# A change to a kernel

A Trainium2 kernel in raw Bass. Each change is traced through the code before it is run; then its result is given, and at the end why.

## The inputs

The reference program's inputs, by name, type and shape:

~~~text
L0_attn_Z_in: float32 [4, 256, 256]
L0_attn_A_l: float32 [32, 32]
L0_attn_r_l: float32 [1]
L0_attn_B_l: float32 [32, 32]
L0_attn_C_l: float32 [32, 32]
L0_ffn_rn_pre1: float32 [256]
L0_ffn_rn_pre2: float32 [256]
L0_ffn_rn_post1: float32 [256]
L0_ffn_rn_post2: float32 [256]
L0_ffn_rn_post: float32 [256]
L0_ffn_w_gate: float32 [256, 1024]
L0_ffn_w_up: float32 [256, 1024]
L0_ffn_w_down: float32 [1024, 256]
L0_ffn_router_w: float32 [256, 8]
L0_ffn_router_scale: float32 [256]
L0_ffn_per_expert_scale: float32 [8]
L0_ffn_we_gate: float32 [8, 256, 128]
L0_ffn_we_up: float32 [8, 256, 128]
L0_ffn_we_down: float32 [8, 128, 256]
L1_attn_w_dkv: float32 [128, 256]
L1_attn_w_q: float32 [256, 256]
L1_attn_w_uk: float32 [256, 128]
L1_attn_w_uv: float32 [256, 128]
L1_attn_w_o: float32 [256, 256]
L1_ffn_wg: float32 [256, 8]
L1_ffn_w1: float32 [8, 128, 256]
L1_ffn_w2: float32 [8, 256, 128]
~~~

## The kernel

This version passes the check below. Parts that the changes do not touch are left out, as marked.

~~~python
from collections import namedtuple
from contextlib import ExitStack
import concourse.bass as bass
from concourse import mybir
F32 = mybir.dt.float32
F32R = mybir.dt.float32r
U32 = mybir.dt.uint32
ALU = mybir.AluOpType
ACT = mybir.ActivationFunctionType
AX = mybir.AxisListType
P = 128
D = 256
TOKENS = 1024
TILES = TOKENS // P
BT = 4
BLK = BT * P
KC = D // P
E = 8
J0 = 8
U0 = J0 + E
U1 = E
LN_EPS = 1e-5
RMS_EPS = 1e-6
ROOT = float(D) ** -0.5
SA = 32
HEADS = 16
HD = D // HEADS
# ... lines 28 to 34 stand in the diff
TOP0 = 2
Z_RING = 3
BASE_OUT = 6
STAGES = ["ffn0", "attn0", "ffn0", "ffn1", "attn1", "ffn1"]
NORMS = [(0, 0), (0, 1), (1, 0), (2, 0), (1, 1), (2, 1), (3, 0), (3, 1), (4, 0), (4, 1), (5, 0), (5, 1)]
HOSTED = (1, 2)
BY_ACT = 7
WA = 2 * D + 2 * P + D + D + 2 * D
W_Q, W_C, W_K, W_V, W_O = 0, 2 * D, 3 * D, 4 * D, 5 * D
PAIRS = HEADS // 2
PAIR = 2 * HD
K_ROWS = 3 * PAIR
ONE_COL = K_ROWS + 4
GROUP = 4
TURN = 7
SUM = 14
OUT_STEPS = (28, 30, 33, 35, 37, 39)
V_STEPS = (25, 41)
LN_STEPS = (57, 61)
Z_STEP = 66
HALF = PAIRS // 2
SLOTS = 16
STACKED = 16 * 9
HALVES = SLOTS // HALF
Stage = namedtuple("Stage", "s kind p gap k before after d0 d1")
FAR = 3.0e38
NA = 3
N_SETUP = 6
def program(nc, x_in, w0, w1, wr, pre, posts, att0, r0, ident_in, cap_in, iota_in, wa, rows_in, bias_in, split_out, z_rows, y_rows,
            out,
            stages=STAGES):
    with ExitStack() as ctx:
# ... lines 67 to 70 left out
        ps = ctx.enter_context(nc.psum_tensor("ps", [P, 8, 512], F32))
# ... lines 72 to 92 left out
        ah = sb("ah", [P, NA, BLK], F32R)
        al = sb("al", [P, NA, BLK], F32R)
# ... lines 95 to 162 left out
        kh, kl = ah, al
# ... lines 164 to 172 left out
        oth, otl = [[t[:, i, :].rearrange("p (t c q) -> p t c q", t=2, c=KC) for t, i in ((a, 2), (a, 2), (a, 2), (q, 0))]
                    for a, q in ((ah, qh), (al, ql))]
# ... lines 175 to 251 left out
        zph_s = sem("slot_z_hi")
# ... lines 253 to 312 left out
        f0, norms = blocks["ffn0"], len(NORMS)
# ... lines 314 to 318 left out
        def zt_count(p):
            return sum(1 for st in plan for b in range(2) if norm(st, b) <= p)
        def norm(st, b):
            return st.p + b * st.gap
        def last_norm(p):
            return max(i for i in range(p) if NORMS[i][1] == NORMS[p][1])
        def x_count(fb):
            return [st.s for st in plan if st.kind == "ffn0" and st.k == fb // 2 * 2][0] + 1
        def hosted(fb):
            return fb - 1 if fb in HOSTED else None
        def pair(n):
            fb, v = divmod(n, U0)
            return fb > 0 and DENSE <= v < LAST
        def dense_unit(v):
            return v if v < DENSE else v - PAIRS0
        def pair_no(n):
            fb, v = divmod(n, U0)
            return PAIRS0 * (fb - 1) + v - DENSE
        def pair_tiles(n):
            return [t for t in (2 * (n % U0 - DENSE), 2 * (n % U0 - DENSE) + 1) if t < SLOT_TILES]
        def y_uses(n):
            return pair_no(n) // 2 + 1
        z_ring = stage[:, :, :].rearrange("p s d -> p (s d)").rearrange("p (r d) -> p r d", r=Z_RING)
        def z_pair(n):
            h, l = [w[:, BASE_OUT + n % 2, :].rearrange("p (c q) -> p c q", c=KC) for w in (w1_h, w1_l)]
            return h, l
        def z_slot(n):
            m = len(pair_tiles(n))
# ... lines 347 to 355 stand in the diff
            return dram[P * t[0]:P * (t[-1] + 1), :].rearrange("(t p) d -> p t d", p=P)
        FIN, HOST = 6, 9
        def units(st, b, kind):
            return {"ffn0": U0, "ffn1": U1}[kind] * ({"ffn0": st.d0, "ffn1": st.d1}[kind] + b * (st.kind == kind))
        def before(st, b):
            return st.kind if b else st.before
        attn1_p = [st.p for st in plan if st.kind == "attn1"][0]
        blocks_before_attn1 = [st.d1 for st in plan if st.kind == "attn1"][0] if "attn1" in stages else 0
        def prepare_at(st, b):
            return 5 if b == 0 and st.before != "ffn0" else 4
        last_ffn0 = max(st.s for st in plan if st.kind == "ffn0")
        WL = 4
        TK = 11
        PV_BANK = 5
        MISC_BANK, OUT_BANK = 6, 7
        def q_bank(b, m):
            return (3, 7 if b else 0)[m]
        def c_bank(b):
            return 2
        def k_bank(b, m):
            return ((1, MISC_BANK), (4, PV_BANK))[b][m]
        def v_bank(n):
            return OUT_BANK if n >= 2 else 2 + n
        def head(hd):
            return hd // 2 % SLOTS, hd % 2
        def pair_scores(gp):
            bank = ps[:, gp % 2, :]
# ... lines 383 to 388 left out
        def _(sp):
            def load_x(b):
                parts = 1 if b else 2
                for i in range(parts):
                    lo, hi = BT * b + BT * i // parts, BT * b + BT * (i + 1) // parts
                    sp.dma_start(x[:, lo:hi, :], x_in[P * lo:P * hi, :].rearrange("(t p) d -> p t d", p=P))\
                      .then_inc(x_in_s[2 * i + b], 16)
            def store(lo, hi):
                sp.dma_start(out[P * lo:P * hi, :].rearrange("(t p) d -> p t d", p=P), x[:, lo:hi, :]).then_inc(out_s, 16)
            def write(b, m, kind):
                hi, lo, hi_s, lo_s = ((qh, ql, qh_s, ql_s), (kh, kl, kh_s, kl_s))[kind]
                sp.wait_ge(hi_s, 2 * b + m + 1)
                sp.wait_ge(lo_s, 2 * b + m + 1)
                for i, src in enumerate((hi, lo)):
                    sp.dma_start(split_out[kind, i, b, P * m:P * (m + 1), :], src[:, m, :].bitcast(F32))\
                      .then_inc(written_s[kind][m], 16)
            def read(h):
# ... lines 406 to 416 left out
                for part, hl in enumerate((0, 0, 1)):
                    src = split_out[1, hl, b, rows, cols].rearrange("(a e r) q -> e r a q", e=2, r=HD)
                    for e in range(2):
                        r = PAIR * part + HD * e
                        sp.dma_start(ks[r:r + HD, slots, e, :].bitcast(F32), src[e]).then_inc(stack_s[i], 16)
            def load_weights(u):
                if u >= NST:
                    sp.wait_ge(w_lo, u - NST + 1)
                src, n = (w0[u], 3 * D) if u < U0 else (w1[u - U0], 2 * D)
                sp.dma_start(stage[:, u % NST, 0:n], src).then_inc(stage_s[u % NST], 16)
            def load_rows(n):
                q = pair_no(n)
                if n % U0 >= DENSE + Z_RING:
                    sp.wait_ge(ztp_ps, q - Z_RING + 1)
                sp.dma_start(z_slot(n), slot_rows(z_rows, n)).then_inc(zrow_s[q % Z_RING], 16)
            def store_rows(n):
                sp.wait_ge(y_s, pair_no(n) + 1)
                sp.dma_start(slot_rows(y_rows, n), y_slot(n)).then_inc(yrow_s[n % 2], 16)
            load_x(0)
            for u in range(U0):
                load_weights(u)
                if u == NST - 1:
                    load_x(1)
            sp.wait_ge(setup_rt, 1)
            sp.dma_start(z_rows.rearrange("(t p) d -> p t d", p=P),
                         tmp[:, 0:1, :].broadcast_to([P, SLOT_TILES, D])).then_inc(zero_in_s, 16)
            for fb in range(1, f0):
                later = [later_weights(fb, v) for v in range(DENSE)]
                later = [U0 + c for c in later if c is not None]
                if later:
                    sp.wait_ge(ztp_ps, PAIRS0 * (fb - 1))
                for u in later:
                    load_weights(u)
                sp.wait_ge(w_lo, later[-1] + 1 if later else U0)
                sp.wait_ge(scat_s, 16 * BT * TOP0 * fb)
                for i in range(Z_RING):
                    load_rows(U0 * fb + DENSE + i)
                for v in range(DENSE, LAST + 2):
                    if v + Z_RING < LAST:
                        load_rows(U0 * fb + v + Z_RING)
                    if v >= DENSE + 2:
# ... lines 458 to 465 stand in the diff
                sp.dma_start(wa_raw, wa).then_inc(wa_s, 16)
                sp.dma_start(bias[:, :], bias_in).then_inc(sel_in_s, 16)
                sp.dma_start(rows_raw, rows_in).then_inc(sel_in_s, 16)
                sp.wait_ge(pad_zero_s, 1)
                for part in range(3):
                    for e in range(2):
                        r = PAIR * part + HD * (1 - e)
                        sp.dma_start(ks[r:r + HD, :, e, :].bitcast(F32),
                                     pad[0:HD, 0:SEQ].bitcast(F32).rearrange("p (o q) -> p o q", o=1)
                                     .broadcast_to([HD, SLOTS, SEQ])).then_inc(zero_s, 16)
                sp.wait_ge(rows_s, 1)
                sp.dma_start(ks[K_ROWS:P, :, :, :].rearrange("p s e q -> p s (e q)").bitcast(F32),
                             pad[K_ROWS:P, :].bitcast(F32).rearrange("p (o q) -> p o q", o=1)
                             .broadcast_to([P - K_ROWS, SLOTS, 2 * SEQ])).then_inc(pad_s, 16)
                sp.wait_ge(zero_s, 6 * 16)
                for m, kind in ((0, 0), (1, 0), (0, 1), (1, 1)):
                    write(0, m, kind)
                for h in range(4):
                    read(h)
                for m, kind in ((0, 0), (0, 1), (1, 0), (1, 1)):
                    write(1, m, kind)
                for h in range(4, 8):
                    read(h)
            sp.wait_ge(x_s[0], len(stages))
            store(0, BT)
            sp.wait_ge(x_half_s, 1)
            store(BT, BT + 2)
# ... lines 493 to 496 left out
        def _(pool):
# ... lines 498 to 506 left out
            def ln_scale(p):
# ... lines 508 to 517 left out
                nc.gpsimd.tensor_scalar(zs_e[:, :], mv[:, :, 1], mul, add, ALU.mult, ALU.add).then_inc(zse_s, 1)
# ... lines 519 to 521 left out
                if p >= BY_ACT:
                    nc.gpsimd.tensor_scalar(mean_n[:, :], mv[:, :, 0], -1.0, None, ALU.mult).then_inc(mean_n_s, 1)
                nc.gpsimd.tensor_tensor(zs[:, :], zs_e[:, :], half[:, :], ALU.pow).then_inc(zs_s, 1)
                if p >= BY_ACT:
                    pool.wait_ge(mean_n_s, p - BY_ACT + 1)
                    pool.wait_ge(zs_s, p + 1)
                    nc.gpsimd.tensor_tensor(shift_z[:, :], mean_n[:, :], zs[:, :], ALU.mult).then_inc(shift_z_s, 1)
            def rms(i, squares, ready, fb, mul, add):
                pool.wait_ge(squares, fb + 1)
                nc.gpsimd.tensor_scalar(ssq_e[:, i, :], ssq[:, i, :], mul, add, ALU.mult, ALU.add).then_inc(rms_e_s, 1)
# ... lines 532 to 538 left out
            def hidden_lo(st, b):
                for c in range(U1):
                    n = U1 * (st.k + b) + c
                    slot = (U0 * f0 + n) % NA
# ... lines 543 to 547 left out
                    if n >= NA:
                        pool.wait_ge(down1_s, n - NA + 1)
                    nc.gpsimd.tensor_tensor(al[:, slot, :], act32[:, n % 2, :], ah[:, slot, :].bitcast(F32),
                                            ALU.subtract).then_inc(al1_s, 1)
                    if before(st, b) == "ffn0" and c == 2:
                        moe_rms(f0 - 1)
                        pool.wait_ge(comb_s, f0)
                    if before(st, b) == "ffn0" and c == 3:
                        sum_rms(f0 - 1)
# ... lines 557 to 601 left out
            for st in plan:
                for b in range(2):
                    if st.kind == "ffn1":
                        if before(st, b) == "ffn0":
                            gather_all(f0 - 1)
# ... lines 607 to 640 left out
        def _(pe):
            def split3(o, lh, ll, rh, rl, start, stop, **kw):
                pe.matmul(o, lh, rh, start=start, stop=False, **kw)
                pe.matmul(o, ll, rh, start=False, stop=False, **kw)
                return pe.matmul(o, lh, rl, start=False, stop=stop, **kw)
# ... lines 646 to 659 left out
            def logits_t(which, bank, first):
                if first:
                    pe.wait_ge(wr_split, 1)
                for kc in range(KC):
                    mm = split3(ps[:, bank, :], wr_h[:, which, kc, :], wr_l[:, which, kc, :],
# ... lines 665 to 671 left out
            def left_downs(st, b):
                if before(st, b) == "ffn0":
                    for i in (LAG, 1):
                        down0(units(st, b, "ffn0") - i)
                if before(st, b) == "ffn1":
                    for i in (LAG, 1):
# ... lines 678 to 689 left out
            def ups(n, g):
# ... lines 691 to 694 left out
                for kc in range(KC):
                    mm = split3(ps[:, 2 * (n % 2) + g, :], w0u_h[:, c, kc, g, :], w0u_l[:, c, kc, g, :],
# ... lines 697 to 702 left out
            def dense_block(st, b):
                for c in range(U0):
# ... lines 705 to 718 left out
                    if c >= LAG:
                        down0(c - LAG)
            def routed_block(st, b):
                fb = st.k + b
                a, host = hosted(fb), HOST
                for v in range(U0):
# ... lines 725 to 731 left out
                    if v == DENSE:
                        down0(n - LAG)
                        turn_rows(n + 1)
                        up_rows(n)
                    elif v == DENSE + 1:
                        down0(n - LAG)
                        turn_rows(n + 1)
                        turn_act(n - 1)
                        up_rows(n)
                    elif DENSE < v < LAST:
                        if v + 1 < LAST:
                            turn_rows(n + 1)
                        turn_act(n - 1)
                        up_rows(n)
                        down0(n - LAG)
                    elif v == LAST:
                        turn_act(n - 1)
                        ups(n, 0)
                        down0(n - LAG)
                        ups(n, 1)
                        down0(n - 1)
                    else:
                        ups(n, 0)
                        if v == 0:
                            pe.wait_ge(acc_s, E - 1)
                            if fb > 1:
                                pe.wait_ge(x_s[hosted(fb - 1)], 2)
                            logits(6, routed["ffn0", fb])
                        if v == 1:
                            ranks(fb)
# ... lines 762 to 768 stand in the diff
                    if v == DENSE - 1:
                        turn_rows(n + 1)
                    if a is not None and v == host:
                        attn0_mt(a, 0)
                        attn0_px(a)
                    if a is not None and v == host + 1:
                        attn0_mt(a, 1)
                        attn0_scores(a, 0)
                    if a is not None and v == host + 2:
                        attn0_scores(a, 1)
                        attn0_out(a, 0)
            def ranks(fb):
                pe.wait_ge(sel_s, fb)
                if fb == 1:
                    pe.wait_ge(setup_rt, 6)
                pe.matmul(ps[:, 7, 0:BT * E], tri[:, :], sel_b[:, :, :].rearrange("p t e -> p (t e)"), start=True, stop=False,
                          skip_group_check=True)
                for t in range(BT):
                    one = sel_b[:, t:t + 1, :]
                    if t + 1 < BT:
                        pe.matmul(ps[:, 7, (t + 1) * E:BT * E].rearrange("p (t e) -> p t e", e=E), ones[:, :],
                                  one.broadcast_to([P, BT - 1 - t, E]), start=False, stop=False, skip_group_check=True)
                    mm = pe.matmul(ps[:, 7, BT * E:(BT + 1) * E], ones[:, :], sel_b[:, t, :], start=False,
                                   stop=t + 1 == BT, skip_group_check=True)
                mm.then_inc(rank_ps, 1)
            held = {}
            def load_table(fb):
                pe.wait_ge(table_s, fb)
                held[fb] = nc.values_load_multi_w_load_instructions(
                    tile_e[0:1, 0:SLOT_TILES], engines=[mybir.EngineType.PE], min_val=0, max_val=E - 1,
                    skip_runtime_bounds_check_because="the table is clamped to the experts on the chip")[1]
            def turn_rows(n):
                q = pair_no(n)
                pe.wait_ge(zrow_s[q % Z_RING], 16 * (q // Z_RING + 1))
                if n % U0 == DENSE:
                    pe.wait_ge(prod_s, n - 1)
                else:
# ... lines 806 to 812 stand in the diff
                q, (hi, lo) = pair_no(n), z_pair(n)
                pe.wait_ge(zph_s, q + 1)
                pe.wait_ge(zpl_s, q + 1)
                pe.wait_ge(prod_s, n - 1 if n % U0 == DENSE else n)
# ... lines 817 to 823 stand in the diff
                pe.wait_ge(prod_s, n + 1)
                if n % U0 >= DENSE + 2:
# ... lines 826 to 832 stand in the diff
                q = pair_no(n)
                if n % U0 > DENSE:
# ... lines 835 to 841 stand in the diff
                fb, v = divmod(n, U0)
                pe.wait_ge(ah_s, n + 1)
                pe.wait_ge(al_s, n + 1)
                if pair(n):
                    down_rows(n)
                    return
                c = dense_unit(v) if fb else v
                if c == 0 and fb:
                    pe.wait_ge(acc_s, E)
                    pe.wait_ge(dn_s, fb)
                if c == J0 and "attn0" in stages:
                    pe.wait_ge(a0_set, 3)
                if c == J0:
                    pe.wait_ge(tk, TK * routed["ffn0", fb] + 1)
                if c == J0 + 1:
                    pe.wait_ge(dn_s, fb + 1)
                if c >= J0 + 2:
                    pe.wait_ge(acc_s, c - J0 - 1)
                base = 4 if c < J0 or (c - J0) % 2 else 6
                for t in range(BT):
                    o = ps[:, base + t // 2, (t % 2) * D:(t % 2 + 1) * D]
                    start = (c == 0 and t % 2 == 0) if c < J0 else True
                    mm = split3(o, ah[:, n % NA, t * P:(t + 1) * P], al[:, n % NA, t * P:(t + 1) * P],
                                w0d_h[:, c, :], w0d_l[:, c, :], start, c >= J0 - 1, skip_group_check=c < J0)
                mm.then_inc(down_s, 1)
            def ffn1(st):
                k = st.k
                for b in range(2):
                    for c in range(U1):
                        n, fb = U1 * (k + b) + c, k + b
                        last_out = before(st, b) == "attn1"
                        if c == 0:
# ... lines 874 to 878 left out
                            if before(st, b) == "ffn0":
                                pe.wait_ge(prod_s, U0 * f0)
                            if fb:
                                pe.wait_ge(tk, TK * routed["ffn1", fb - 1] + 1)
                            logits_t(1, 3, not f0)
# ... lines 884 to 894 left out
                        for kc in range(KC):
                            mm = split3(ps[:, n % 3, :], w1_h[:, c, kc * P:(kc + 1) * P], w1_l[:, c, kc * P:(kc + 1) * P],
# ... lines 897 to 900 left out
                        if c >= LAG:
                            down1(n - LAG)
            def down1(n):
                c, slot = n % U1, (U0 * f0 + n) % NA
                pe.wait_ge(al1_s, n + 1)
                if f0 or n >= 2:
                    pe.wait_ge(acc_s, E + n - 1)
                if n == 1:
                    pe.wait_ge(dn_s, f0)
                if "attn1" in stages and n == U1 * 2:
                    pe.wait_ge(yt_s, 8)
                for t in range(BT):
                    mm = split3(ps[:, 6 - 2 * (n % 2) + t // 2, (t % 2) * D:(t % 2 + 1) * D],
                                ah[:, slot, t * P:(t + 1) * P], al[:, slot, t * P:(t + 1) * P],
# ... lines 915 to 962 left out
            def project_q(b, m):
                if b and m == 0:
                    pe.wait_ge(v_s, 2)
                for kc in range(KC):
                    w = W_Q + kc * D + m * P
                    mm = split3(ps[:, q_bank(b, m), :], wa_h[:, w:w + P], wa_l[:, w:w + P], zh[:, kc, :], zl[:, kc, :],
                                kc == 0, kc == KC - 1)
                mm.then_inc(q_ps, 1)
            def project_c(b):
                if b:
                    pe.wait_ge(v_s, 1)
                for kc in range(KC):
                    w = W_C + kc * P
                    mm = split3(ps[:, c_bank(b), :], wa_h[:, w:w + P], wa_l[:, w:w + P], zh[:, kc, :], zl[:, kc, :],
                                kc == 0, kc == KC - 1)
                mm.then_inc(c_ps, 1)
            def project_k(b, m):
# ... lines 980 to 985 left out
                split3(ps[:, k_bank(b, m), :], wa_h[:, w:w + P], wa_l[:, w:w + P], ch[:, :], cl[:, :], True, True)\
                    .then_inc(k_ps, 1)
            def project_v(n):
# ... lines 989 to 996 left out
                for i in range(2):
                    t = 2 * (n % 2) + i
                    mm = split3(ps[:, v_bank(n), i * D:(i + 1) * D], ch[:, t * P:(t + 1) * P],
# ... lines 1000 to 1083 left out
            def out_project(n, t):
                pe.wait_ge(oth_s, 2 * n + t + 1)
                pe.wait_ge(otl_s, 2 * n + t + 1)
                for kc in range(KC):
                    w = W_O + kc * D
                    mm = split3(ps[:, out_bank(n, t), 0:D], oth[n][:, t, kc, :], otl[n][:, t, kc, :],
# ... lines 1090 to 1127 left out
            last = st._replace(before=st.kind, d0=f0, d1=blocks["ffn1"])
            left_downs(last, 0)
        @block.scalar
        def _(act):
            def weights_hi(u):
                act.wait_ge(stage_s[u % NST], 16 * (u // NST + 1))
                raw = stage[:, u % NST, :]
                if u < U0:
                    if u == 0:
                        act.wait_ge(pre_s, 16)
                    for kc in range(KC):
                        nc.scalar.activation(w0u_h[:, u, kc, :, :], raw[:, kc * D:(kc + 1) * D], ACT.Copy,
                                             scale=pre_c[:, int(u >= J0), kc:kc + 1])
                    nc.scalar.activation(w0d_h[:, u, :], raw[:, 2 * D:3 * D], ACT.Copy).then_inc(w_hi, 1)
                else:
                    nc.scalar.activation(w1_h[:, u - U0, :], raw[:, 0:2 * D], ACT.Copy).then_inc(w_hi, 1)
            def normalise(p):
                b = NORMS[p][1]
                act.wait_ge(shift_z_s, p - BY_ACT + 1)
                act.wait_ge(zt_s, KC * zt_count(last_norm(p)))
                for t in range(BT):
                    a = nc.scalar.activation(z2[:, b, t, :], x[:, BT * b + t, :], ACT.Identity, bias=shift_z[:, t:t + 1],
                                             scale=zs[:, t:t + 1])
                a.then_inc(z_s, 1)
            def z_hi(p):
                for kc in range(KC):
                    act.wait_ge(zt_s, KC * (zt_count(p) - 1) + kc + 1)
                    nc.scalar.activation(zh[:, kc, :], ps[:, kc, :], ACT.Copy).then_inc(zh_s, 1)
            def squares(i, src, wait, before, done):
                act.wait_ge(*wait)
                if before[1]:
                    act.wait_ge(*before)
                for t in range(BT):
                    a = nc.scalar.activation(sq[:, t, :], src(t), ACT.Square, accum_out=ssq[:, i, t:t + 1])
                a.then_inc(done, 1)
            def logits_t_out(n, bank):
                act.wait_ge(lgt_ps_s, n + 1)
                nc.scalar.activation(lgt, ps[0:E, bank, :], ACT.Copy).then_inc(lgt_s, 1)
            def exps(n):
                act.wait_ge(lsh_s, n + 1)
                nc.scalar.activation(lex[:, :, :], lsh[:, :, :], ACT.Exp).then_inc(lex_s, 1)
            def gelu(n):
                act.wait_ge(gu_s, n + 1)
                if n >= 2:
                    act.wait_ge(prod_s, n - 1)
# ... lines 1173 to 1179 stand in the diff
            def act_hi(n):
# ... lines 1181 to 1187 stand in the diff
                if n >= NA:
                    act.wait_ge(down_s, n - NA + 1)
                nc.scalar.activation(dst, src, ACT.Copy).then_inc(ah_s, 1)
            def rows_hi(n):
# ... lines 1192 to 1198 stand in the diff
                    act.wait_ge(x_s[(n // U0 - 1) % 2], x_count(n // U0 - 1))
# ... lines 1200 to 1206 stand in the diff
                act.wait_ge(gate_s, fb)
                nc.scalar.activation(macc[:, t, :], macc[:, t, :], ACT.Copy, scale=gate_w[:, fb % 2, t, 0:1])\
                  .then_inc(scaled_s, 1)
            def dense_squares(fb):
                squares(0, lambda t: ps[:, 4 + t // 2, (t % 2) * D:(t % 2 + 1) * D],
                        (down_s, U0 * (fb + 1) if fb else J0), (csq_s, fb), dsq_s)
            def moe_squares(fb):
                squares(1, lambda t: macc[:, t, :], (mc_s, BT * fb) if fb else (acc_s, E), (dsq_s, fb + 1), msq_s)
            def sum_squares(fb):
                squares(2, lambda t: comb[:, t, :], (comb_s, fb + 1), (msq_s, fb + 1), csq_s)
            def left_hi(st, b):
                if before(st, b) == "ffn0":
                    act_hi(units(st, b, "ffn0") - 1)
            def ffn0(st):
                for b in range(2):
                    (routed_block if st.k + b else dense_block)(st, b)
            def dense_block(st, b):
                for c in range(U0):
                    if c == 0:
                        z_hi(norm(st, b))
                        weights_hi(1)
                    if c + 2 < U0:
                        weights_hi(c + 2)
                    if c:
                        act_hi(c - 1)
                    if c == 2:
                        logits_t_out(routed["ffn0", 0], 6)
# ... lines 1234 to 1236 left out
                    if c == J0 + 1:
                        dense_squares(0)
            def routed_block(st, b):
                fb = st.k + b
                a, host = hosted(fb), HOST
                for v in range(U0):
# ... lines 1243 to 1258 left out
                    if v == DENSE:
                        act_hi(n - 1)
                        rows_hi(n + 1)
                    elif v:
                        if pair(n + 1):
                            if v >= DENSE:
                                rows_hi(n + 1)
                        act_hi(n - 1)
                    if v == LAST:
                        y_out(n - 2)
                    gelu(n)
                    if v == DENSE - 1:
                        rows_hi(n + 1)
                    if DENSE + 2 <= v < LAST:
                        y_out(n - 2)
                    if v == LAST:
# ... lines 1275 to 1284 left out
            def ffn1(st):
                p, k = st.p, st.k
                for b in range(2):
                    for c in range(U1):
                        n, fb = U1 * (k + b) + c, k + b
                        if c == 0:
# ... lines 1291 to 1297 left out
                            if before(st, b) == "ffn0":
                                dense_squares(f0 - 1)
                        act.wait_ge(h1_s, n + 1)
                        if n >= NA:
                            act.wait_ge(down1_s, n - NA + 1)
                        if n >= 2:
                            act.wait_ge(al1_s, n - 1)
                        elif n == 0 and f0:
                            act.wait_ge(al_s, U0 * f0)
# ... lines 1307 to 1309 left out
                        nc.scalar.activation(ah[:, (U0 * f0 + n) % NA, :], ps[:, n % 3, :], ACT.Relu).then_inc(ah1_s, 1)
                        if c == (1 if before(st, b) == "ffn0" else 2):
                            exps(routed["ffn1", fb])
                        if before(st, b) == "ffn0" and c in (1, 2):
                            for t in range(2):
                                scale_first(f0 - 1, 2 * (c - 1) + t)
                        if before(st, b) == "ffn0" and c == 2:
                            moe_squares(f0 - 1)
                        if before(st, b) == "ffn0" and c == 3:
                            sum_squares(f0 - 1)
                        if c == prepare_at(st, b) + 1 and p + b + 1 < norms:
                            normalise(p + b + 1)
                        if fb == 1 and c == 2 and "attn1" in stages:
                            act.wait_ge(wa_s, 16)
                            nc.scalar.activation(wa_h[:, :], wa_raw, ACT.Copy).then_inc(wah_s, 1)
                        if fb == 1 and c == 4 and "attn1" in stages:
                            act.wait_ge(sel_in_s, 32)
                            nc.scalar.activation(pad[K_ROWS:P, :], rows_raw, ACT.Copy).then_inc(rows_s, 1)
            def q_hi(b, m):
# ... lines 1329 to 1331 left out
                nc.scalar.activation(qh[:, m, :], ps[:, q_bank(b, m), :], ACT.Copy, scale=-(HD ** -0.5)).then_inc(qh_s, 1)
            def c_hi(b):
                act.wait_ge(c_ps, b + 1)
                nc.scalar.activation(ch[:, :], ps[:, c_bank(b), :], ACT.Copy).then_inc(ch_s, 1)
            def k_hi(b, m):
# ... lines 1337 to 1339 left out
                nc.scalar.activation(kh[:, m, :], ps[:, k_bank(b, m), :], ACT.Copy).then_inc(kh_s, 1)
            def v_out(n):
# ... lines 1342 to 1346 left out
                nc.scalar.activation(va[:, t:t + 2, :, 0:HD], ps[:, v_bank(n), :].rearrange("p (t h d) -> p t h d", t=2, d=HD),
                                     ACT.Copy).then_inc(v_s, 1)
# ... lines 1349 to 1385 left out
            def shift_out(g):
# ... lines 1387 to 1390 left out
                nc.scalar.activation(qs[K_ROWS:P, slot:slot + 2, :],
                                     ps[K_ROWS:P, 2, :].rearrange("p (a q) -> p a q", a=2), ACT.Copy).then_inc(sht_s, 1)
# ... lines 1393 to 1398 left out
            def out_t(g):
# ... lines 1400 to 1402 left out
                nc.scalar.activation(ot[g // 4 % 2][:, g % 4, :], ps[:, PV_BANK, g % 2 * SEQ:(g % 2 + 1) * SEQ], ACT.Copy).then_inc(ot_s, 1)
            def out_hi(n, t):
                act.wait_ge(o2_ps, 2 * n + t + 1)
                nc.scalar.activation(oth[n][:, t, :, :].rearrange("p c q -> p (c q)"), ps[:, out_bank(n, t), 0:D], ACT.Copy)\
                  .then_inc(oth_s, 1)
            def attn0_mt(a, i):
                act.wait_ge(mt_ps_s, 2 * a + i + 1)
                nc.scalar.activation(mt[:, i, :, :], ps[:, 7, :], ACT.Copy).then_inc(mt_s, 1)
# ... lines 1411 to 1426 left out
        def _(dve):
# ... lines 1428 to 1430 left out
            def weights_lo(u):
                dve.wait_ge(w_hi, u + 1)
                raw = stage[:, u % NST, :]
                if u < U0:
                    for kc in range(KC):
                        V.scalar_tensor_tensor(w0u_l[:, u, kc, :, :].rearrange("p g m -> p (g m)"), raw[:, kc * D:(kc + 1) * D],
                                               pre_c[:, int(u >= J0), kc:kc + 1],
                                               w0u_h[:, u, kc, :, :].rearrange("p g m -> p (g m)").bitcast(F32),
                                               ALU.mult, ALU.subtract)
# ... lines 1440 to 1444 left out
            def router_weights():
# ... lines 1446 to 1448 left out
                for kc in range(KC):
                    V.tensor_scalar(wr_raw[:, 0, kc, :], wr_raw[:, 0, kc, :], pre_c[:, 2, kc:kc + 1], ROOT,
                                    ALU.mult, ALU.mult).then_inc(step, 1)
# ... lines 1452 to 1473 left out
            def normalise(p):
# ... lines 1475 to 1483 left out
                for t in range(BT):
                    i = V.tensor_scalar(z2[:, b, t, :], x[:, BT * b + t, :], mv[:, t, 0:1], zs[:, t:t + 1],
                                        ALU.subtract, ALU.mult)
# ... lines 1487 to 1519 left out
            def expert_weights(n, kind, slot):
                dve.wait_ge(lex_s, n + 1)
                tdone()
                tstep(V.tensor_tensor(em[:, :, :], lex[:, :, :], selm[:, :, :], ALU.mult))
# ... lines 1524 to 1528 left out
                tstep(V.tensor_tensor(gs[:, :, :], em[:, :, :], erec[:, :].rearrange("p (t o) -> p t o", o=1)
                                      .broadcast_to([P, BT, E]), ALU.mult))
                tdone()
                if kind == "ffn0":
                    pes = post_b[:, 3 * D:3 * D + E].rearrange("p (o e) -> p o e", o=1).broadcast_to([P, BT, E])
                    tstep(V.tensor_tensor(aff[:, slot, :, :], gs[:, :, :], pes, ALU.mult))
                else:
# ... lines 1536 to 1540 left out
                    tstep(V.scalar_tensor_tensor(aff[:, slot, :, :], gs1[:, :, :], 0.5, selm[:, :, :], ALU.mult, ALU.mult))
                assert steps["tk"] == TK * (n + 1)
            def accumulate(sums, ready, count, total, e, base, slot, n_tk):
                dve.wait_ge(ready, count)
                if e == 0:
                    dve.wait_ge(tk, n_tk)
                if total:
                    dve.wait_ge(acc_s, total)
                for t in range(BT):
                    o = ps[:, base + t // 2, (t % 2) * D:(t % 2 + 1) * D]
                    a = aff[:, slot, t, e:e + 1]
                    if e == 0:
                        i = V.tensor_scalar(sums[:, t, :], o, a, None, ALU.mult)
                    else:
                        i = V.scalar_tensor_tensor(sums[:, t, :], o, a, sums[:, t, :], ALU.mult, ALU.add)
                i.then_inc(acc_s, 1)
            def acc0(n):
                fb, c = divmod(n, U0)
                if c < J0 or fb:
                    return
                e = c - J0
                accumulate(macc, down_s, n + 1, e, e, 6 if e % 2 == 0 else 4, 0, TK * (routed["ffn0", 0] + 1))
            def product(n):
                dve.wait_ge(gelu_s, n + 1)
                if n >= 2:
                    dve.wait_ge(ah_s, n - 1)
                    dve.wait_ge(al_s, n - 1)
                if pair(n):
# ... lines 1569 to 1575 stand in the diff
                     .then_inc(prod_s, 1)
            def act_lo(n):
                dve.wait_ge(ah_s, n + 1)
                if n >= NA:
# ... lines 1580 to 1593 stand in the diff
                steps["rt"] = steps.get("rt", 0) + 1
            def rdone():
                dve.wait_ge(rt, steps["rt"])
            def chosen():
                return eq[:, :, :, 0:TOP0].rearrange("p t e r -> p t r e")
            def select(fb):
                tdone()
                if fb > 1:
                    dve.wait_ge(rank_ps, fb - 1)
                V.tensor_copy(sel_b[:, :, :], selm[:, :, :]).then_inc(sel_s, 1)
            def places(fb):
                dve.wait_ge(rank_ps, fb)
                if fb == 1:
                    dve.wait_ge(setup_rt, 6)
                count = ps[:, 7, BT * E:(BT + 1) * E].rearrange("p (e o) -> p e o", o=1)
                rstep(V.tensor_tensor(r_gt[:, :, :], count.broadcast_to([P, E, BT]),
                                      thresholds.rearrange("p (o k) -> p o k", o=1).broadcast_to([P, E, BT]), ALU.is_gt))
                rdone()
                rstep(V.tensor_reduce(r_nt[:, :], r_gt[:, :, :], AX.X, ALU.add))
                rdone()
                rstep(V.tensor_tensor(r_lt[:, :, :], lower[:, :, :],
                                      r_nt[:, :].rearrange("p (o e) -> p o e", o=1).broadcast_to([P, E, E]), ALU.mult))
                rdone()
                rstep(V.tensor_reduce(r_base[:, :], r_lt[:, :, :], AX.X, ALU.add))
                rdone()
                rstep(V.tensor_tensor(r_pos[:, :, :], ps[:, 7, 0:BT * E].rearrange("p (t e) -> p t e", e=E),
                                      r_base[:, :].rearrange("p (o e) -> p o e", o=1).broadcast_to([P, BT, E]), ALU.add))
                rdone()
                rstep(V.tensor_tensor(r_sel[:, :, :, :], chosen(),
                                      r_pos[:, :, :].rearrange("p t (o e) -> p t o e", o=1)
                                      .broadcast_to([P, BT, TOP0, E]), ALU.mult))
# ... lines 1625 to 1631 left out
                rstep(V.scalar_tensor_tensor(r_end[:, :], r_nt[0:1, :], float(P), r_base[0:1, :], ALU.mult, ALU.add))
# ... lines 1633 to 1642 left out
            def gates(fb):
                tdone()
                rstep(V.tensor_tensor(r_sel[:, :, :, :], chosen(),
                                      aff[:, fb % 2, :, :].rearrange("p t (o e) -> p t o e", o=1)
                                      .broadcast_to([P, BT, TOP0, E]), ALU.mult))
                rdone()
                V.tensor_reduce(gate_w[:, fb % 2, :, :], r_sel[:, :, :, :], AX.X, ALU.add).then_inc(gate_s, 1)
            def combine(fb, t):
                dve.wait_ge(gath_s[t], 16 * TOP0 * fb)
                dve.wait_ge(scaled_s, BT * (fb - 1) + t + 1)
                V.scalar_tensor_tensor(macc[:, t, :], tmp[:, t, :], gate_w[:, fb % 2, t, 1:2], macc[:, t, :],
                                       ALU.mult, ALU.add).then_inc(mc_s, 1)
            def dense_norm(fb):
# ... lines 1656 to 1658 left out
                for t in range(BT):
                    i = V.scalar_tensor_tensor(comb[:, t, :], ps[:, 4 + t // 2, (t % 2) * D:(t % 2 + 1) * D],
                                               rinv[:, 0, t:t + 1], post_b[:, 0:D], ALU.mult, ALU.mult)
                i.then_inc(dn_s, 1)
            def moe_norm(fb):
# ... lines 1664 to 1669 left out
                for t in range(BT):
                    i = V.scalar_tensor_tensor(tmp[:, t, :], macc[:, t, :], rinv[:, 1, t:t + 1],
                                               post_b[:, D:2 * D], ALU.mult, ALU.mult)
# ... lines 1673 to 1675 left out
            def finish0(fb, b):
                dve.wait_ge(rc_s, fb + 1)
                dve.wait_ge(comb_s, fb + 1)
                for t in range(BT):
                    i = V.scalar_tensor_tensor(tmp[:, t, :], comb[:, t, :], rinv[:, 2, t:t + 1],
                                               post_b[:, 2 * D:3 * D], ALU.mult, ALU.mult)
# ... lines 1682 to 1700 left out
            def dense_block(st, b):
                for c in range(U0):
# ... lines 1703 to 1723 left out
                    if c == J0 + 2:
                        dense_norm(0)
            def routed_block(st, b):
                fb = st.k + b
                a, host = hosted(fb), HOST
                for v in range(U0):
# ... lines 1730 to 1742 left out
                    if v == DENSE:
                        act_lo(n - 1)
                        rows_lo(n + 1)
                    elif v:
                        if pair(n + 1) and v >= DENSE:
# ... lines 1748 to 1758 left out
                    if v == DENSE - 1:
# ... lines 1760 to 1769 left out
                    if v == LAST:
# ... lines 1771 to 1786 left out
            def ffn1(st):
                p, k = st.p, st.k
                for b in range(2):
                    for c in range(U1):
# ... lines 1791 to 1813 left out
                        if c == 1 and after_ffn0:
                            dense_norm(f0 - 1)
                        if c in (1, 2) and after_ffn0:
                            for t in range(2):
                                combine(f0 - 1, 2 * (c - 1) + t)
                        if c == 3 and after_ffn0:
                            moe_norm(f0 - 1)
                        if c == 4 and after_ffn0:
                            finish0(f0 - 1, 1)
# ... lines 1823 to 1830 left out
            def acc1(n):
# ... lines 1832 to 1839 left out
                for t in range(BT):
                    xt = x[:, BT * b + t, :]
                    i = V.scalar_tensor_tensor(xt, ps[:, base + t // 2, (t % 2) * D:(t % 2 + 1) * D],
                                               aff[:, b, t, e:e + 1], xt, ALU.mult, ALU.add)
# ... lines 1844 to 1849 left out
            def q_lo(b, m):
# ... lines 1851 to 1853 left out
                V.scalar_tensor_tensor(ql[:, m, :], ps[:, q_bank(b, m), :], -(HD ** -0.5), qh[:, m, :].bitcast(F32),
                                       ALU.mult, ALU.subtract).then_inc(ql_s, 1)
# ... lines 1856 to 1924 left out
            def shift_hi(g):
                m, hi, lo = shifts(g)
# ... lines 1927 to 1931 left out
                V.tensor_copy(hi.bitcast(F32R), m).then_inc(shh_s, 1)
            def shift_lo(g):
                m, hi, lo = shifts(g)
                dve.wait_ge(shh_s, g + 1)
                V.tensor_tensor(lo, m, hi, ALU.subtract).then_inc(shl_s, 1)
            def out_norm(n, t):
# ... lines 1938 to 1944 left out
                V.tensor_tensor(on[:, t, :].rearrange("p (h d) -> p h d", d=HD), o[:, :, 0:HD],
                                rec[:, t, :].rearrange("p (h o) -> p h o", o=1).broadcast_to([P, HEADS, HD]),
                                ALU.mult).then_inc(on_s, 1)
# ... lines 1948 to 1960 left out
            def attn0_setup():
                dve.wait_ge(const_s, 16 * N_SETUP)
                for t in range(2):
                    i = V.tensor_scalar(m0[:, t, :], ident[:, :], r0c[:, 0:1], None, ALU.mult)
# ... lines 1965 to 1990 left out
def kernel(**inputs):
# ... lines 1992 to 1996 left out
    dense = [f[n].reshape(KC, P, J0, P) for n in ("w_gate", "w_up")]
# ... lines 1998 to 2000 left out
    down = np.concatenate([f["w_down"].reshape(J0, P, D), f["we_down"]])
# ... lines 2002 to 2032 left out
    split_out = nc.dram_tensor("split_out", (2, 2, 2, D, BLK), F32, kind="Internal").ap()
# ... lines 2034 to 2037 left out
~~~

## The check

Each version is built for the chip and then run in the instruction-level simulator with its race detector on. The run must end, and the outputs must be finite and agree with the reference within bounds. A version can fail by a data race, a semaphore race, a deadlock, NaN or inf, wrong values, a read of memory that it has not written, or a refusal by the build. The simulator fills memory that was never written with NaN and refuses most reads of bytes that still belong to an earlier tile.

## Change 1, to the kernel above

~~~diff
--- before.py
+++ after.py
@@ -28,7 +28,7 @@
 SLOT = 32
 SEQ = 256
 LAG = 2
-DENSE = 6
+DENSE = 5
 LAST = U0 - (J0 - DENSE)
 PAIRS0 = LAST - DENSE
 SLOT_TILES = 2 * PAIRS0 - 1
@@ -347,9 +347,13 @@
             return z_ring[:, pair_no(n) % Z_RING, 0:m * D].rearrange("p (t d) -> p t d", t=m)
         def y_slot(n):
             return tmp[:, 2 * (n % 2):2 * (n % 2) + len(pair_tiles(n)), :]
+        z_bank, u_bank = [2 * (DENSE % 2) + i for i in range(2)]
+        at_bank, y_bank = [2 - 2 * (DENSE % 2) + i for i in range(2)]
         def later_weights(fb, v):
-            if fb >= f0 - 2 and 2 <= v < 5:
-                return v - 2 + 3 * (fb - f0 + 2)
+            if fb == f0 - 2 and 1 <= v < 4:
+                return v - 1
+            if fb == f0 - 1 and 2 <= v < 4:
+                return v + 1
             return dense_unit(v) if fb == f0 - 1 and v >= LAST else None
         def slot_rows(dram, n):
             t = pair_tiles(n)
@@ -458,8 +462,10 @@
                         store_rows(U0 * fb + v - 2)
                     if v == LAST - 1 and fb == f0 - 1:
                         sp.wait_ge(ztp_ps, PAIRS0 * fb)
-                        load_weights(U0 + DENSE)
-                        load_weights(U0 + DENSE + 1)
+                        for c in range(DENSE, J0 - 1):
+                            load_weights(U0 + c)
+                    if v == LAST + 1 and fb == f0 - 1:
+                        load_weights(U0 + J0 - 1)
             if "attn1" in stages:
                 for b in range(2):
                     sp.wait_ge(x_s[b], last_ffn0 + 1)
@@ -762,7 +768,7 @@
                         if v == LAST + 1:
                             pe.wait_ge(y_s, PAIRS0 * fb)
                         ups(n, 1)
-                        if LAG <= v < DENSE:
+                        if LAG <= v < DENSE or v >= LAST + LAG:
                             down0(n - LAG)
                     if v == 3:
                         load_table(fb)
@@ -806,7 +812,7 @@
                     pe.wait_ge(zpl_s, q)
                 for kc in range(KC):
                     for j in range(len(pair_tiles(n))):
-                        mm = pe.transpose(ps[:, 0, kc * 2 * P + j * P:kc * 2 * P + (j + 1) * P],
+                        mm = pe.transpose(ps[:, z_bank, kc * 2 * P + j * P:kc * 2 * P + (j + 1) * P],
                                           z_slot(n)[:, j, kc * P:(kc + 1) * P], ident[:, :])
                 mm.then_inc(ztp_ps, 1)
             def up_rows(n):
@@ -817,7 +823,7 @@
                 for j, t in enumerate(pair_tiles(n)):
                     e = bass.ds(held[n // U0][t] + J0, 1)
                     for kc in range(KC):
-                        mm = split3(ps[:, 1, j * D:(j + 1) * D], hi[:, kc, j * P:(j + 1) * P], lo[:, kc, j * P:(j + 1) * P],
+                        mm = split3(ps[:, u_bank, j * D:(j + 1) * D], hi[:, kc, j * P:(j + 1) * P], lo[:, kc, j * P:(j + 1) * P],
                                     w0u_h[:, e, kc, :, :], w0u_l[:, e, kc, :, :], kc == 0, kc == KC - 1)
                 mm.then_inc(gu_s, 1)
             def turn_act(n):
@@ -826,7 +832,7 @@
                     pe.wait_ge(ah_s, n - 1)
                     pe.wait_ge(al_s, n - 1)
                 for j in range(len(pair_tiles(n))):
-                    mm = pe.transpose(ps[:, 2, (n % 2) * D + j * P:(n % 2) * D + (j + 1) * P],
+                    mm = pe.transpose(ps[:, at_bank, (n % 2) * D + j * P:(n % 2) * D + (j + 1) * P],
                                       act32[:, n % 2, j * P:(j + 1) * P], ident[:, :])
                 mm.then_inc(at_ps, 1)
             def down_rows(n):
@@ -835,7 +841,7 @@
                     pe.wait_ge(y_s, q)
                 for j, t in enumerate(pair_tiles(n)):
                     e = bass.ds(held[n // U0][t] + J0, 1)
-                    mm = split3(ps[:, 3, j * D:(j + 1) * D], ah[:, n % NA, j * P:(j + 1) * P],
+                    mm = split3(ps[:, y_bank, j * D:(j + 1) * D], ah[:, n % NA, j * P:(j + 1) * P],
                                 al[:, n % NA, j * P:(j + 1) * P], w0d_h[:, e, :], w0d_l[:, e, :], True, True)
                 mm.then_inc(down_s, 1)
             def down0(n):
@@ -1173,7 +1179,7 @@
                 if pair(n):
                     m = len(pair_tiles(n))
                     nc.scalar.activation(gel[:, n % 2, 0:m * P].rearrange("p (t h) -> p t h", t=m),
-                                         ps[:, 1, 0:m * D].rearrange("p (t g h) -> p t g h", t=m, g=2)[:, :, 0, :],
+                                         ps[:, u_bank, 0:m * D].rearrange("p (t g h) -> p t g h", t=m, g=2)[:, :, 0, :],
                                          ACT.Gelu_apprx_tanh).then_inc(gelu_s, 1)
                 else:
                     nc.scalar.activation(gel[:, n % 2, :], ps[:, 2 * (n % 2), :], ACT.Gelu_apprx_tanh).then_inc(gelu_s, 1)
@@ -1181,7 +1187,7 @@
                 if pair(n):
                     act.wait_ge(at_ps, pair_no(n) + 1)
                     w = P * len(pair_tiles(n))
-                    dst, src = ah[:, n % NA, 0:w], ps[:, 2, (n % 2) * D:(n % 2) * D + w]
+                    dst, src = ah[:, n % NA, 0:w], ps[:, at_bank, (n % 2) * D:(n % 2) * D + w]
                 else:
                     act.wait_ge(prod_s, n + 1)
                     dst, src = ah[:, n % NA, :], act32[:, n % 2, :]
@@ -1192,7 +1198,7 @@
                 act.wait_ge(ztp_ps, pair_no(n) + 1)
                 w = P * len(pair_tiles(n))
                 nc.scalar.activation(z_pair(n)[0][:, :, 0:w],
-                                     ps[:, 0, :].rearrange("p (c q) -> p c q", c=KC)[:, :, 0:w], ACT.Copy).then_inc(zph_s, 1)
+                                     ps[:, z_bank, :].rearrange("p (c q) -> p c q", c=KC)[:, :, 0:w], ACT.Copy).then_inc(zph_s, 1)
             def y_out(n):
                 act.wait_ge(down_s, n + 1)
                 if n % U0 == DENSE:
@@ -1200,7 +1206,7 @@
                 if pair_no(n) >= 2:
                     act.wait_ge(yrow_s[n % 2], 16 * (y_uses(n) - 1))
                 m = len(pair_tiles(n))
-                nc.scalar.activation(y_slot(n), ps[:, 3, 0:m * D].rearrange("p (t d) -> p t d", t=m), ACT.Copy)\
+                nc.scalar.activation(y_slot(n), ps[:, y_bank, 0:m * D].rearrange("p (t d) -> p t d", t=m), ACT.Copy)\
                   .then_inc(y_s, 1)
             def scale_first(fb, t):
                 act.wait_ge(gath_s[t], 16 * TOP0 * fb)
@@ -1569,7 +1575,7 @@
                     m = len(pair_tiles(n))
                     V.tensor_tensor(act32[:, n % 2, 0:m * P].rearrange("p (t h) -> p t h", t=m),
                                     gel[:, n % 2, 0:m * P].rearrange("p (t h) -> p t h", t=m),
-                                    ps[:, 1, 0:m * D].rearrange("p (t g h) -> p t g h", t=m, g=2)[:, :, 1, :], ALU.mult)\
+                                    ps[:, u_bank, 0:m * D].rearrange("p (t g h) -> p t g h", t=m, g=2)[:, :, 1, :], ALU.mult)\
                      .then_inc(prod_s, 1)
                 else:
                     V.tensor_tensor(act32[:, n % 2, :], gel[:, n % 2, :], ps[:, 2 * (n % 2) + 1, :], ALU.mult)\
@@ -1580,14 +1586,14 @@
                     dve.wait_ge(down_s, n - NA + 1)
                 if pair(n):
                     w = P * len(pair_tiles(n))
-                    dst, src, hi = al[:, n % NA, 0:w], ps[:, 2, (n % 2) * D:(n % 2) * D + w], ah[:, n % NA, 0:w]
+                    dst, src, hi = al[:, n % NA, 0:w], ps[:, at_bank, (n % 2) * D:(n % 2) * D + w], ah[:, n % NA, 0:w]
                 else:
                     dst, src, hi = al[:, n % NA, :], act32[:, n % 2, :], ah[:, n % NA, :]
                 V.tensor_tensor(dst, src, hi.bitcast(F32), ALU.subtract).then_inc(al_s, 1)
             def rows_lo(n):
                 dve.wait_ge(zph_s, pair_no(n) + 1)
                 w, (hi, lo) = P * len(pair_tiles(n)), z_pair(n)
-                V.tensor_tensor(lo[:, :, 0:w], ps[:, 0, :].rearrange("p (c q) -> p c q", c=KC)[:, :, 0:w],
+                V.tensor_tensor(lo[:, :, 0:w], ps[:, z_bank, :].rearrange("p (c q) -> p c q", c=KC)[:, :, 0:w],
                                 hi[:, :, 0:w].bitcast(F32), ALU.subtract).then_inc(zpl_s, 1)
             def rstep(i):
                 i.then_inc(rt, 1)
~~~

### Trace

1. Hunks in order.
 - Constants: `DENSE` 6 to 5. With `U0` = 16, `J0` = 8, `LAST` goes 14 to 13. `PAIRS0` stays 8 and `SLOT_TILES` stays 15.
 - Bank names: `z_bank, u_bank` = 2, 3 and `at_bank, y_bank` = 0, 1. They were 0, 1 and 2, 3.
 - `later_weights`: block f0-2 takes units 0, 1, 2 at v = 1, 2, 3. Block f0-1 takes 3, 4 at v = 2, 3, then `dense_unit(v)` from v = 13.
 - SP: weights 5 and 6 load at v = 12, weight 7 at v = 14 (`stage`, `stage_s`, `w_lo`).
 - PE: `down0(n - LAG)` is added for v >= 15.
 - The remaining hunks rename banks in `turn_rows`, `up_rows`, `turn_act`, `down_rows`, `gelu`, `act_hi`, `rows_hi`, `y_out`, `product`, `act_lo`, `rows_lo`.

2. Are all users of a bank renamed consistently? Transpose of rows: written by `turn_rows`, read by `rows_hi` and `rows_lo`, all `z_bank`. Up: `up_rows`, `gelu`, `product`, all `u_bank`. Activation transpose: `turn_act`, `act_hi`, `act_lo`, all `at_bank`. Down: `down_rows`, `y_out`, both `y_bank`. The operand extents are as before, so each remains within its 512-column bank.

3. Entry into the pairs. Dense unit v uses banks 2*(v%2) and 2*(v%2)+1, and U0 is even. Unit 3 has banks 2, 3; unit 4 has 0, 1. At v = 4 PE calls `turn_rows(n + 1)`, writing bank 2 for unit 5 after `pe.wait_ge(prod_s, n - 1)`, with n the pair unit. The count covers unit 3, the last user of banks 2 and 3. Unit 4 may still be read in banks 0, 1, which are different banks. `up_rows(5)` writes bank 3 under the same count. `turn_act(5)` first waits `prod_s, n + 1`, so unit 4 has left bank 0 and bank 1. The first `down_rows(5)`, at v = 7, comes after it. The parity swap closes this end.

4. Exit. Unit 13 is odd and writes banks 2, 3. `turn_act(12)` precedes `ups(13, 0)` and waits the product of unit 12, so bank 3 is free. Bank 2 was last read by the two halves of pair 12, and `up_rows(12)` waited `zph_s` and `zpl_s`. Unit 14 writes bank 0, formerly `at_bank`: `down0(n - 1)` at v = 13 waited `ah_s` and `al_s` for unit 12, the last readers. It writes bank 1 after `pe.wait_ge(y_s, PAIRS0 * fb)`, placed before `ups(n, 1)`. That closes the y reads. The Trainium skill's PSUM page makes any two engines in one bank and quadrant a collision; these waits order them.

5. Is each unit's down run exactly once? v = 2, 3, 4 run downs 0, 1, 2. v = 5 runs 3, v = 6 runs 4, v = 7 runs pair 5, and so on to v = 12 with pair 10. v = 13 runs 11 and 12. v = 14 meets neither half of `LAG <= v < DENSE or v >= LAST + LAG`. v = 15 runs 13. `left_downs` runs `LAG` and 1 back, units 14 and 15. The old order also left 14 and 15. Without the added clause unit 13 would be lost; with it the sequence is gapless and `down_s` keeps its numbering.

6. Does the late down hold up the ring of three? ACT at v = 15 runs `act_hi(14)`, needing `down_s` >= 12 within the block; v = 13 gave 13 of them. `gelu(15)` needs `prod_s` 14. `down0(13)` needs `ah_s` 14, given by `act_hi(13)` at v = 14. `act_hi(15)` needs 13. No cycle.

7. `dense_unit(13, 14, 15)` = 5, 6, 7. So `w0d_h[:, c, :]` is consumed for all eight dense units, and unit 7 carries the stop. The accumulation in banks 4, 5 opens at c = 0 only. `down_rows` starts groups in bank 1, not 4 or 5, so it clears none of their bits.

8. Parity of the y slots: pair units 5, 7, 9, 11 have `n % 2` = 1 and pair numbers 0, 2, 4, 6 in block 1. Units 6, 8, 10, 12 have 0 and numbers 1, 3, 5, 7. `y_uses` gives 1, 2, 3, 4 in either set, so `yrow_s[n % 2]` counts match its waits. In block 2, pair 8 is unit 5, odd again, use 5. The one-tile last pair is unit 12, number 7, tile 14, with size 1 everywhere through `pair_tiles`.

9. SP row traffic: v runs 5 to 14. `load_rows` up front covers 5, 6, 7, then v + 3 < 13 covers 8 to 12. `store_rows(v - 2)` from v = 7 covers 5 to 12. Eight each. ACT `y_out`: v = 7 to 12 gives 5 to 10, v = 13 gives 11 first; the call for 12 lies in lines left out, whose old form served the same position relative to `LAST`.

10. Weights, with f0 = 4 from two ffn0 stages of two blocks. Block 2 prefix over range(5): 16, 17, 18. Block 3: 19, 20. The waits are `w_lo` 19 and 21 before z rows overlay `stage`. Those units are prepared at v = 2 and 3, ahead of the v = 4 row transpose. Does moving unit 18 to v = 3 matter? A load left at v = 4 would sit near `rows_lo`; none remains there.

11. Tail in block 3: at v = 12 SP waits `ztp_ps` 24, given by `turn_rows(12)` at v = 11, so the z ring is idle. It loads 21 (wait `w_lo` 20) and 22 (wait 21). The loop at v = 14 stores row pair 12, then loads 23. The `NST` definition is left out, but the ring size (three slots of 2*D) fits two stages of 3*D. Under that, 23 waits `w_lo` 22, produced at v = 13. Weight 23 is due at v = 15, and `y_s` 24 comes from ACT near v = 13. No cycle. Were 23 loaded at v = 12 instead, SP would wait there for v = 13's weight before storing rows 11 and 12; the split avoids that.

12. `z_pair` borrows `w1_h[:, 6 + n % 2]`. Weight 6 (v = 14) overwrites the even slot, last read by `up_rows(12)`. Weight 7 (v = 15) overwrites the odd slot, last read by unit 11. `at_ps` for unit 12 follows `up_rows(12)` on PE, and ACT has consumed it before v = 14. Weight 5 at v = 13 lands in slot 5, outside the borrowed slots.

13. `FIN` = 6 and `HOST` = 9 stay. `y_out(5)` now comes at v = 7, and its first use of `tmp` waits `x_s` for the previous block. A finish at v = 6 on DVE would precede it. The exact lines are left out. `load_table` at v = 3 still precedes the first `held` use, at v = 5. The pool's scatter must now finish for v = 4; its neighbours are left out and cannot be traced. The hosted work that is printed, at 9 to 11, stays inside the pairs.

14. Weighing: the riskiest new access is `turn_rows` and `up_rows` in banks 2, 3 beside dense unit 4, closed by `pe.wait_ge(prod_s, n - 1)` with the parity-derived banks. At the exit `pe.wait_ge(y_s, PAIRS0 * fb)` closes bank 1. The residual risk is a deadlock from unseen scatter or finish placement. No printed line shows a fault, so the forecast is a pass.

Verdict before the run: it passes the check (chance of passing: 77 in 100).

### Result

The version passed the check. It also gave the right result on a Trainium2 chip.

## Why change 1 passed

A near version deadlocked:

~~~text
DeadlockException: Deadlock detected!
simulate(): machine quiescent with 31 timeline(s) still parked — deadlock:
  core 0 I-124: parked on SemWait { wait: SyncWait { sync_type: semaphore, id: 113, ant_name: Some("weights_lo"), wait_mode: sem_ge_imm, wait_value: Some(17), wait_reg: None }, receive_overhead_ns: 0 }
  core 0 I-2456: parked on SemWait { wait: SyncWait { sync_type: semaphore, id: 126, ant_name: Some("prod_ready"), wait_mode: sem_ge_imm, wait_value: Some(33), wait_reg: None }, receive_overhead_ns: 29 }
[cut]
~~~

From that version to this one:

~~~diff
--- before.py
+++ after.py
@@ -769,5 +769,5 @@
                             pe.wait_ge(y_s, PAIRS0 * fb)
                         ups(n, 1)
-                        if LAG <= v < DENSE:
+                        if LAG <= v < DENSE or v >= LAST + LAG:
                             down0(n - LAG)
                     if v == 3:
~~~

The place most easily broken is the tail of a routed block. With `DENSE = 5`, `LAST` is 13, and the downs run so far are 0 to 12. The pass v = 14 runs none, and `left_downs` or its counterpart in the next block handles only units 14 and 15. Unit 13 must therefore run at v = 15, which `or v >= LAST + LAG` (13 + 2) provides. When `LAST` was 14, the `v == LAST` branch itself ran 12 and 13, so no clause was needed.

Without the clause, block 1 never issues `down0(29)`. `down_s` can then reach only 31, not 32, before block 2's own downs. `dense_squares(1)` waits for `U0 * (fb + 1)` = 32. The next down, `down0(32)`, first waits `pe.wait_ge(dn_s, fb)` = 2, which follows those squares. This closes a cycle.

The message fits. `prod_ready` at 33 is unit 32's product, in block 2. `weights_lo` at 17 is unit 16's weights, which are prepared in block 2. Both waits are likely downstream of the stall. The message is cut and does not show the `down_s` wait, and the call that places `dense_squares(1)` is left out. The deciding rule comes from the code: every unit's down must be issued exactly once, because later waits count them.

The trace in hindsight. The forecast was right. Step 5 decided it: it lists the downs and finds that unit 13 would be lost without the clause. It did not follow that loss to the deadlock.

Step 10 is false in "Those units are prepared at v = 2 and 3": `return v - 1` gives unit 16 at v = 1, 17 at v = 2 and 18 at v = 3; only 19 and 20 come at 2 and 3.

Steps 9, 11 and 13 leaned on left-out lines: the `y_out` call for unit 12, `NST`, and the finish and scatter placement. The wait value 17 agrees with two stages, since `load_weights(18)` waits u - NST + 1. The pass settles the doubt about scatter and finish for this run.

To carry over. When the boundary between phases of a software-pipelined loop moves, list every unit whose delayed work is issued in each trip through the tail and check that none is skipped. A skipped unit leaves a cumulative semaphore one short of the next block's wait.
